# Residual codebook-quantized linear layer with LoRA, then residual per-batch expert mixing

A Trainium2 kernel in raw Bass, and a series of changes to it. Each change is traced through the code, then its result is given.

The vector engine builds group scales and sorted codebook thresholds, adds the LoRA delta that TensorE leaves in `delta_ps`, and quantizes the weight in two halves with `quantize`. TensorE turns the quantized row blocks with `turn`, and ScalarE and VectorE split the result into `m_hi` and `m_lo`. The chosen expert matrices, with one added on their diagonals, form block-diagonal `blocks`, which `make_z` applies to `x`; ScalarE and GpSimd split that into `z_hi` and `z_lo`. `product` sums three matmuls per chunk into rotating banks of `out_ps`, and ScalarE copies each bank into `out_sb`, which SP stores. Every engine runs its own instruction stream, and only hand-placed semaphores order them: `dve_step` counts vector steps, and `z_copied`, `out_copied`, `delta_used` and others guard the reuse of PSUM banks.

## The reference

~~~python
import numpy as np
import jax
import jax.numpy as jnp
def _softmax(x, axis=-1):
    return jax.nn.softmax(x, axis=axis)
def _gelu(x):
    return jax.nn.gelu(x, approximate=True)
def _silu(x):
    return jax.nn.silu(x)
def _sigmoid(x):
    return jax.nn.sigmoid(x)
def _layernorm(x, axis=-1, eps=1e-05):
    m = jnp.mean(x, axis=axis, keepdims=True)
    v = jnp.var(x, axis=axis, keepdims=True)
    return (x - m) / jnp.sqrt(v + eps)
def _scatter_add(tgt, idx, src, axis=0):
    return tgt.at[idx].add(src)
def _segment_sum(src, seg, n):
    return jax.ops.segment_sum(src, seg, n)
kernel_name = 'mk_cond_resid_d2_seqx_r8_1b612b'
def setup_inputs(seed: int=0):
    np.random.seed(seed)
    _w = jnp.asarray
    def _rec_inputs():
        import jax
        import jax.numpy as jnp
        _rk = jax.random.key(seed)
        x = -0.000125 + 0.9999 * jax.random.normal(jax.random.fold_in(_rk, 1), (64, 32, 512), jnp.float32)
        _lenS = 32 - jax.random.randint(jax.random.fold_in(_rk, 7), (64,), 0, max(1, 32 // 4) + 1, jnp.int32)
        _lenS2 = 32 - jax.random.randint(jax.random.fold_in(_rk, 8), (64,), 0, max(1, 32 // 4) + 1, jnp.int32)
        condB_codebook = -0.0625 + 0.715345 * jax.random.normal(jax.random.fold_in(_rk, 11), (64,), jnp.float32)
        itok_B_0_15 = jax.random.randint(jax.random.fold_in(_rk, 12), (64,), 0, 16, jnp.int32)
        return (x, condB_codebook, itok_B_0_15)
    x, condB_codebook, itok_B_0_15 = _rec_inputs()
    def _L0_cond_setup():
        import jax, jax.numpy as jnp
        import numpy as np
        GROUP = 128
        LORA_ALPHA = 32.0
        LORA_RANK = 64
        key = jax.random.key(seed)
        k1, k2, k3, k4 = jax.random.split(key, 4)
        O, I = (512, 512)
        x = jax.random.normal(k1, (4, 256, I), dtype=jnp.float32)
        weight = jax.random.normal(k2, (O, I), dtype=jnp.float32) * 0.02
        wg = weight.reshape(O, I // GROUP, GROUP)
        scale_log = jnp.log(jnp.clip(jnp.max(jnp.abs(wg), axis=2, keepdims=True), 1e-05))
        codebook = jnp.array([-1.0, -0.25, 0.0, 1.0], dtype=jnp.float32)
        lora_A = jax.random.normal(k3, (LORA_RANK, I), dtype=jnp.float32) * 0.02
        lora_B = jax.random.normal(k4, (O, LORA_RANK), dtype=jnp.float32) * 0.02
        return {'x': x, 'weight': weight, 'scale_log': scale_log, 'codebook': codebook, 'lora_A': lora_A, 'lora_B': lora_B}
    _L0_cond_all = _L0_cond_setup()
    _L0_cond_in = {k: v for k, v in _L0_cond_all.items() if k in ('weight', 'scale_log', 'lora_A', 'lora_B')}
    del _L0_cond_all
    def _L1_cond_setup():
        import jax, jax.numpy as jnp
        import numpy as np
        B, C, T = (64, 32, 512)
        S, D = (16, 32)
        key = jax.random.key(seed)
        k1, k2, k3 = jax.random.split(key, 3)
        x = jax.random.normal(k1, (B, C, T), dtype=jnp.float32)
        condition = jax.random.randint(k2, (B,), 0, S, dtype=jnp.int64)
        bound = float(np.sqrt(6.0 / C))
        weights = jax.random.uniform(k3, (S, C, D), dtype=jnp.float32, minval=-bound, maxval=bound)
        return {'x': x, 'condition': condition, 'weights': weights}
    _L1_cond_all = _L1_cond_setup()
    _L1_cond_in = {k: v for k, v in _L1_cond_all.items() if k in ('weights',)}
    del _L1_cond_all
    return {'x': x, 'condB_codebook': condB_codebook, 'itok_B_0_15': itok_B_0_15, 'L0_cond_weight': _L0_cond_in['weight'], 'L0_cond_scale_log': _L0_cond_in['scale_log'], 'L0_cond_lora_A': _L0_cond_in['lora_A'], 'L0_cond_lora_B': _L0_cond_in['lora_B'], 'L1_cond_weights': _L1_cond_in['weights']}
def reference(x, condB_codebook, itok_B_0_15, L0_cond_weight, L0_cond_scale_log, L0_cond_lora_A, L0_cond_lora_B, L1_cond_weights):
    import jax
    import jax.numpy as jnp
    def _L0_cond_ref(x, weight, scale_log, codebook, lora_A, lora_B):
        import jax, jax.numpy as jnp
        import numpy as np
        GROUP = 128
        LORA_ALPHA = 32.0
        LORA_RANK = 64
        O, I = weight.shape
        lora_delta = lora_B @ lora_A * (LORA_ALPHA / LORA_RANK)
        cb = codebook / jnp.clip(jnp.max(jnp.abs(codebook)), 1e-08)
        scale = jnp.exp(scale_log)
        wg = (weight + lora_delta).reshape(O, I // GROUP, GROUP)
        normalized = wg / scale
        thresholds = (cb[:-1] + cb[1:]) * 0.5
        idx = jnp.searchsorted(thresholds, normalized, side='left')
        quantized = cb[idx]
        w = jax.lax.stop_gradient(quantized - normalized) + normalized
        w_q = (w * scale).reshape(O, I)
        w_eff = w_q + lora_delta
        return x @ w_eff.T
    def _L1_cond_ref(x, condition, weights):
        import jax, jax.numpy as jnp
        import numpy as np
        B, C, T = (64, 32, 512)
        S, D = (16, 32)
        W = weights[condition]
        return jnp.einsum('bct,bcd->bdt', x, W)
    x = x + _L0_cond_ref(x, L0_cond_weight, L0_cond_scale_log, condB_codebook, L0_cond_lora_A, L0_cond_lora_B)
    x = x + _L1_cond_ref(x, itok_B_0_15, L1_cond_weights)
    return x
_drawn_inputs = setup_inputs
def setup_inputs(seed=0):
    import zlib
    import numpy as np
    out = dict(_drawn_inputs(seed))
    spreads = {}
    factors = {}
    for name, (base, spread) in spreads.items():
        noise = np.random.default_rng([zlib.crc32(name.encode()), seed]).standard_normal(out[name].shape)
        drawn = base * np.exp(spread * noise) if base else spread * noise
        out[name] = jnp.asarray(drawn.astype(out[name].dtype))
    for name, factor in factors.items():
        out[name] = (out[name] * factor).astype(out[name].dtype)
    return out
~~~

## The kernel

This version passes the check below.

~~~python
from contextlib import ExitStack
import concourse.bass as bass
from concourse import mybir
ALU = mybir.AluOpType
ACT = mybir.ActivationFunctionType
F32 = mybir.dt.float32
F32R = mybir.dt.float32r
I32 = mybir.dt.int32
AX_X = mybir.AxisListType.X
P = 128
BIG = 1.5e38
SLOTS = 8
LORA_SCALE = 32.0 / 64.0
LOG2E = 1.4426950408889634
LN2_HI = 0.693359375
LN2_LO = -2.12194440e-4
ROUND = 1.5 * 2.0 ** 23 + 127.0
EXP_COEFFS = [1 / 5040.0, 1 / 720.0, 1 / 120.0, 1 / 24.0, 1 / 6.0, 0.5, 1.0]
def build(nc, x, codebook, tokens, weight, scale_log, lora_a, lora_b, experts, out):
    B, C, T = x.shape
    O, I = weight.shape
    R = lora_a.shape[0]
    L = codebook.shape[0]
    G = scale_log.shape[1]
    NE = experts.shape[0]
    PB = P // C
    RT = B * C // P
    OC = O // P
    IC = I // P
    HALVES = 2
    HO = O // HALVES
    UH = OC // HALVES
    NB_OUT = 3
    STORES = ((4, 4, 4, 4), (4, 4, 4, 2, 1, 1))
    LT = 2
    POOL_SLOTS = (4, 0)
    KEEP_WARM = 20
    WARM_UP = 10
    Z_FIRST = (11,1,1)
    EARLY = sum(Z_FIRST)
    TURN_AT = (12,14)
    assert G == IC and T == I and L == 64
    x_rows = x.rearrange("b c t -> (b c) t").rearrange("(r p) t -> p r t", p=P)
    out_rows = out.rearrange("b c t -> (b c) t").rearrange("(r p) t -> p r t", p=P)
    picked_dram = nc.dram_tensor("picked_dram", (B, C * C), F32, kind="Internal").ap()
    with ExitStack() as ctx:
        def sb(name, shape, dt=F32):
            return ctx.enter_context(nc.sbuf_tensor(name, shape, dt))
        def bank(name, shape):
            return ctx.enter_context(nc.psum_tensor(name, shape, F32))
        def sem(name):
            return ctx.enter_context(nc.semaphore(name))
        x_sb = sb("x_sb", [P, RT, T])
        w_sb = sb("w_sb", [P, OC, I])
        la_sb = sb("la_sb", [R, I])
        lb_sb = sb("lb_sb", [P, OC, R])
        slog = sb("slog", [P, OC, G])
        cb_raw = sb("cb_raw", [P, L])
        tok_sb = sb("tok_sb", [B, 1], I32)
        picked = sb("picked", [B, C * C])
        blocks = sb("blocks", [P, RT, P])
        ident = sb("ident", [P, P])
        cb = sb("cb", [P, L])
        half_cb = sb("half_cb", [P, L])
        cbmax = sb("cbmax", [P, 2])
        tree = sb("tree", [P, L + 1])
        used = sb("used", [P, L])
        unused = sb("unused", [P, L])
        level = sb("level", [P, L])
        held = sb("held", [P, L + 1])
        step = sb("step", [P, L])
        step_up = sb("step_up", [P, L])
        key = sb("key", [P, L])
        junk = sb("junk", [P, 1 + SLOTS, L])
        top = sb("top", [P, SLOTS])
        top_step = sb("top_step", [P, SLOTS])
        base = sb("base", [P, 1])
        count = sb("count", [P, 1])
        count_i = sb("count_i", [P, 1], I32)
        warm_sb = sb("warm_sb", [P, 1])
        NSC = OC * G
        e_x = sb("e_x", [P, NSC])
        e_t = sb("e_t", [P, NSC])
        e_k = sb("e_k", [P, NSC])
        e_r = sb("e_r", [P, NSC])
        e_2k = sb("e_2k", [P, NSC])
        e_p = sb("e_p", [P, 2, NSC])
        scale = sb("scale", [P, OC, G])
        rscale = sb("rscale", [P, OC, G])
        scale_diag = sb("scale_diag", [P, UH, G, P])
        HI = UH * I
        lbt = sb("lbt", [R, O])
        norm = sb("norm", [P, HI])
        jump = sb("jump", [P, 7, HI])
        acc = sb("acc", [P, HI])
        diff = acc
        quant = w_sb
        m_hi = sb("m_hi", [P, IC, O], F32R)
        m_lo = sb("m_lo", [P, IC, O], F32R)
        z_hi = sb("z_hi", [P, RT, IC, P], F32R)
        z_lo = sb("z_lo", [P, RT, IC, P], F32R)
        z_sb = x_sb
        out_sb = x_sb
        delta_ps = bank("delta_ps", [P, UH, I])
        turn_ps = bank("turn_ps", [P, IC, P])
        z_ps = [bank(f"z_ps{i}", [P, IC, P]) for i in range(2)]
        out_ps = bank("out_ps", [P, NB_OUT, 512])
        turn_bank = [turn_ps[:] if u != 1 else out_ps[:, 2].rearrange("p (i n) -> p i n", i=IC) for u in range(OC)]
        early_z = [z_ps[0][:], z_ps[1][:]] + [out_ps[:, k].rearrange("p (i n) -> p i n", i=IC) for k in range(2)]
        def z_bank_no(r):
            return r % (4 if r < EARLY else 2)
        lora_in = sem("lora_in")
        slog_in = sem("slog_in")
        cb_in = sem("cb_in")
        tok_in = sem("tok_in")
        w_in = [sem(f"w_in{u}") for u in range(OC)]
        XD = RT // LT
        x_in = [sem(f"x_in{i}") for i in range(XD)]
        picked_in = sem("picked_in")
        blocks_clear = sem("blocks_clear")
        picked_ready = sem("picked_ready")
        pool_step = sem("pool_step")
        ident_ready = sem("ident_ready")
        blocks_ready = sem("blocks_ready")
        lbt_turned = sem("lbt_turned")
        lbt_ready = sem("lbt_ready")
        delta_ready = sem("delta_ready")
        delta_used = sem("delta_used")
        picked_out = sem("picked_out")
        scale_ready = sem("scale_ready")
        scale_diag_ready = sem("scale_diag_ready")
        jump_ready = sem("jump_ready")
        pool_sum_ready = sem("pool_sum_ready")
        quant_ready = sem("quant_ready")
        warm = sem("warm")
        z_copied = sem("z_copied")
        turned = sem("turned")
        m_hi_ready = sem("m_hi_ready")
        m_lo_ready = sem("m_lo_ready")
        z_ready = sem("z_ready")
        z_hi_ready = sem("z_hi_ready")
        z_lo_ready = sem("z_lo_ready")
        out_ready = sem("out_ready")
        out_copied = sem("out_copied")
        stored = sem("stored")
        dve_step = sem("dve_step")
        search_step = sem("search_step")
        block = ctx.enter_context(nc.Block())
        @block.sync
        def _(sp):
            sp.dma_start(tok_sb[:], tokens.rearrange("(b o) -> b o", o=1)).then_inc(tok_in, 16)
            sp.dma_start(slog[:], scale_log.rearrange("(u p) g one -> p u (g one)", p=P)).then_inc(slog_in, 16)
            sp.dma_start(lb_sb[:], lora_b.rearrange("(u p) r -> p u r", p=P)).then_inc(lora_in, 16)
            sp.dma_start(la_sb[:], lora_a).then_inc(lora_in, 16)
            def load_w(u):
                sp.dma_start(w_sb[:, u], weight[u * P:(u + 1) * P]).then_inc(w_in[u], 16)
            def load_x(i):
                rows = slice(i * LT, (i + 1) * LT)
                sp.dma_start(x_sb[:, rows], x_rows[:, rows]).then_inc(x_in[i], 16)
            load_w(0)
            load_w(1)
            load_x(0)
            sp.wait_ge(picked_ready, 1)
            sp.dma_start(picked_dram, picked[:]).then_inc(picked_out, 16)
            load_x(1)
            sp.wait_ge(picked_out, 16)
            sp.wait_ge(blocks_clear, 1)
            for q in range(PB):
                sp.dma_start(blocks[q * C:(q + 1) * C, :, q * C:(q + 1) * C],
                             picked_dram.rearrange("(r q) (c d) -> q c r d", q=PB, c=C)[q]
                             ).then_inc(blocks_ready, 16)
            for i in range(2, XD):
                load_x(i)
                if i == XD // 2:
                    load_w(2)
                    load_w(3)
            sent = 0
            for h in range(HALVES):
                r = 0
                for k in STORES[h]:
                    sent += 1
                    sp.wait_ge(out_copied, h * RT + r + k)
                    sp.dma_start(out_rows[:, r:r + k, h * HO:(h + 1) * HO],
                                 out_sb[:, r:r + k, h * HO:(h + 1) * HO]).then_inc(stored, 16)
                    r += k
            sp.wait_ge(stored, 16 * sent)
        @block.gpsimd
        def _(pool):
            nc.gpsimd.memset(ident[:], 0.0).then_inc(pool_step, 1)
            pool.wait_ge(pool_step, 1)
            nc.gpsimd.affine_select(out=ident[:], in_=ident[:], compare_op=ALU.not_equal, fill=1.0, base=0,
                                    pattern=[[-1, P]], channel_multiplier=1).then_inc(ident_ready, 1)
            pool.wait_ge(tok_in, 16)
            nc.gpsimd.indirect_dma_start(picked[:], None, experts.rearrange("e c d -> e (c d)"),
                                         bass.IndirectOffsetOnAxis(ap=tok_sb[:, 0:1], axis=0)).then_inc(picked_in, 16)
            nc.gpsimd.memset(blocks[:], 0.0).then_inc(blocks_clear, 1)
            pool.wait_ge(picked_in, 16)
            diagonal = picked[:, 0:C * C:C + 1]
            nc.gpsimd.tensor_scalar(diagonal, diagonal, 1.0, None, ALU.add).then_inc(picked_ready, 1)
            for s in range(1, POOL_SLOTS[0]):
                pool.wait_ge(jump_ready, s + 1)
                if s > 1:
                    pool.wait_ge(pool_sum_ready, s - 1)
                nc.gpsimd.tensor_tensor(jump[:, 0], jump[:, 0], jump[:, s], ALU.add).then_inc(pool_sum_ready, 1)
            for r in range(RT):
                pool.wait_ge(z_copied, r + 1)
                flat = z_hi[:, r].rearrange("p i n -> p (i n)")
                nc.gpsimd.tensor_tensor(z_lo[:, r].rearrange("p i n -> p (i n)"), z_sb[:, r],
                                        flat.bitcast(F32), ALU.subtract).then_inc(z_lo_ready, 1)
        @block.scalar
        def _(act):
            act.dma_start(cb_raw[:], codebook.rearrange("(o l) -> o l", o=1).broadcast_to([P, L])
                          ).then_inc(cb_in, 16)
            act.wait_ge(ident_ready, 1)
            nc.scalar.activation(warm_sb[:], ident[:, 0:1], ACT.Copy).then_inc(warm, 1)
            act.wait_ge(lbt_turned, 1)
            nc.scalar.activation(lbt[:], turn_ps[0:R].rearrange("p a b -> p (a b)"), ACT.Copy,
                                 scale=LORA_SCALE).then_inc(lbt_ready, 1)
            act.wait_ge(scale_ready, 1)
            for u in range(UH):
                for g in range(G):
                    nc.scalar.activation(scale_diag[:, u, g], ident[:], ACT.Copy,
                                         scale=scale[:, u, g:g + 1]).then_inc(scale_diag_ready, 1)
            def high_z(r):
                act.wait_ge(z_ready, r + 1)
                bank = early_z[z_bank_no(r)]
                nc.scalar.activation(z_hi[:, r], bank, ACT.Copy).then_inc(z_hi_ready, 1)
                nc.scalar.activation(z_sb[:, r], bank.rearrange("p i n -> p (i n)"), ACT.Copy
                                     ).then_inc(z_copied, 1)
            def high_m(u):
                act.wait_ge(turned, u + 1)
                nc.scalar.activation(m_hi[:, :, u * P:(u + 1) * P], turn_bank[u], ACT.Copy).then_inc(m_hi_ready, 1)
            def copy_out(n):
                h, r = n // RT, n % RT
                act.wait_ge(out_ready, n + 1)
                nc.scalar.activation(out_sb[:, r, h * HO:(h + 1) * HO], out_ps[:, n % NB_OUT, 0:HO],
                                     ACT.Copy).then_inc(out_copied, 1)
            for u in range(UH):
                for r in range(sum(Z_FIRST[:u]), sum(Z_FIRST[:u + 1])):
                    high_z(r)
                high_m(u)
            for r in range(sum(Z_FIRST[:UH]), EARLY):
                high_z(r)
            for r in range(RT):
                if r + EARLY < RT:
                    high_z(r + EARLY)
                copy_out(r)
                if r == TURN_AT[0]:
                    high_m(2)
                if r == TURN_AT[1]:
                    high_m(3)
            for n in range(RT, 2 * RT):
                copy_out(n)
        @block.tensor
        def _(pe):
            pe.wait_ge(ident_ready, 1)
            for _ in range(WARM_UP):
                nc.tensor.matmul(delta_ps[:, 0, 0:P], ident[:], ident[:], start=True, stop=True)
            pe.wait_ge(lora_in, 32)
            for u in range(OC):
                last = nc.tensor.transpose(turn_ps[0:R, u, :], lb_sb[:, u, :], ident[:])
            last.then_inc(lbt_turned, 1)
            def delta(u):
                if u == 0:
                    pe.wait_ge(lbt_ready, 1)
                if u == UH:
                    pe.wait_ge(delta_used, 1)
                nc.tensor.matmul(delta_ps[:, u % UH], lbt[:, u * P:(u + 1) * P], la_sb[:], start=True,
                                 stop=True).then_inc(delta_ready, 1)
            def make_z(r):
                pe.wait_ge(x_in[r // (RT // XD)], 16)
                if r == 0:
                    pe.wait_ge(blocks_ready, 16 * PB)
                before = [t for t in range(r) if z_bank_no(t) == z_bank_no(r)]
                if before:
                    pe.wait_ge(z_copied, before[-1] + 1)
                for i in range(IC):
                    last = nc.tensor.matmul(early_z[z_bank_no(r)][:, i, :], x_sb[:, r, i * P:(i + 1) * P], blocks[:, r, :],
                                            start=True, stop=True)
                last.then_inc(z_ready, 1)
            def turn(u):
                pe.wait_ge(quant_ready, u + 1)
                if u == 0:
                    pe.wait_ge(scale_diag_ready, UH * G)
                if u >= UH:
                    pe.wait_ge(m_lo_ready, u if u > UH else 1)
                own = slice(u * P, (u + 1) * P)
                for i in range(IC):
                    chunk = slice(i * P, (i + 1) * P)
                    if u >= UH:
                        last = nc.tensor.transpose(turn_bank[u][:, i, :], quant[:, u, chunk], ident[:])
                        continue
                    nc.tensor.matmul(turn_bank[u][:, i, :], quant[:, u, chunk], scale_diag[:, u, i], start=True, stop=False)
                    if i == u:
                        nc.tensor.matmul(turn_bank[u][:, i, :], ident[:], ident[:], start=False, stop=False)
                    last = nc.tensor.matmul(turn_bank[u][:, i, :], la_sb[:, chunk], lbt[:, own], start=False, stop=True)
                last.then_inc(turned, 1)
            def product(n):
                h, r = n // RT, n % RT
                if r == 0:
                    pe.wait_ge(m_hi_ready, (h + 1) * UH)
                    pe.wait_ge(m_lo_ready, (h + 1) * UH)
                if h == 0:
                    pe.wait_ge(z_hi_ready, r + 1)
                    pe.wait_ge(z_lo_ready, r + 1)
                    before = [t for t in range(EARLY) if z_bank_no(t) == 2 + n]
                    if before:
                        pe.wait_ge(z_copied, before[-1] + 1)
                if n >= NB_OUT:
                    pe.wait_ge(out_copied, n - NB_OUT + 1)
                dst = out_ps[:, n % NB_OUT, 0:HO]
                cols = slice(h * HO, (h + 1) * HO)
                k = 0
                for i in range(IC):
                    for zz, mm in ((z_lo, m_hi), (z_hi, m_lo), (z_hi, m_hi)):
                        last = nc.tensor.matmul(dst, zz[:, r, i, :], mm[:, i, cols], start=(k == 0),
                                                stop=(k == 3 * IC - 1))
                        k += 1
                last.then_inc(out_ready, 1)
            delta(0)
            delta(1)
            delta(2)
            delta(3)
            for _ in range(KEEP_WARM):
                nc.tensor.matmul(out_ps[:, 2, 0:P], ident[:], ident[:], start=True, stop=True)
            make_z(0)
            for r in range(1, Z_FIRST[0]):
                make_z(r)
            turn(0)
            for r in range(Z_FIRST[0], sum(Z_FIRST[:2])):
                make_z(r)
            turn(1)
            for r in range(sum(Z_FIRST[:UH]), EARLY):
                make_z(r)
            for r in range(RT):
                if r + EARLY < RT:
                    make_z(r + EARLY)
                product(r)
                if r == TURN_AT[0]:
                    turn(2)
                if r == TURN_AT[1]:
                    turn(3)
            for n in range(RT, 2 * RT):
                product(n)
        @block.vector
        def _(dve):
            done = [0]
            def run(ins):
                done[0] += 1
                ins.then_inc(dve_step, 1)
                return done[0]
            def need(n):
                dve.wait_ge(dve_step, n)
            V = nc.vector
            dve.wait_ge(slog_in, 16)
            s_in = slog[:].rearrange("p u g -> p (u g)")
            a = run(V.tensor_scalar(e_x[:], s_in, -87.0, 88.0, ALU.max, ALU.min))
            dve.wait_ge(cb_in, 16)
            b = run(V.tensor_reduce(cbmax[:, 0:1], cb_raw[:], AX_X, ALU.max, apply_absolute_value=True))
            need(a)
            a = run(V.tensor_scalar(e_t[:], e_x[:], LOG2E, ROUND, ALU.mult, ALU.add))
            need(b)
            b = run(V.tensor_scalar(cbmax[:, 1:2], cbmax[:, 0:1], 1e-8, None, ALU.max))
            need(a)
            a = run(V.tensor_scalar(e_k[:], e_t[:], ROUND, None, ALU.subtract))
            need(b)
            b = run(V.reciprocal(cbmax[:, 0:1], cbmax[:, 1:2]))
            need(a)
            a = run(V.scalar_tensor_tensor(e_r[:], e_k[:], -LN2_HI, e_x[:], ALU.mult, ALU.add))
            need(b)
            b = run(V.tensor_scalar(cb[:], cb_raw[:], cbmax[:, 0:1], None, ALU.mult))
            need(a)
            a = run(V.scalar_tensor_tensor(e_r[:], e_k[:], -LN2_LO, e_r[:], ALU.mult, ALU.add))
            need(b)
            b = run(V.tensor_scalar(half_cb[:], cb[:], 0.5, None, ALU.mult))
            run(V.tensor_scalar(e_2k[:].bitcast(I32), e_t[:].bitcast(I32), 23, None, ALU.logical_shift_left))
            run(V.memset(tree[:, 0:1], -BIG))
            run(V.memset(tree[:, L:L + 1], BIG))
            run(V.memset(held[:, 0:1], 0.0))
            need(b)
            b = run(V.tensor_tensor(tree[:, 1:L], half_cb[:, 0:L - 1], half_cb[:, 1:L], ALU.add))
            need(a)
            a = run(V.tensor_scalar(e_p[:, 0], e_r[:], EXP_COEFFS[0], None, ALU.mult))
            n_exp = 1
            s = L // 4
            while s >= 1:
                nodes, low, high = tree[:, s:L:2 * s], tree[:, 0:L:2 * s], tree[:, 2 * s:L + 1:2 * s]
                need(b)
                b = run(V.tensor_tensor(nodes, nodes, low, ALU.max))
                need(a)
                a = run(V.scalar_tensor_tensor(e_p[:, n_exp % 2], e_p[:, (n_exp - 1) % 2], EXP_COEFFS[n_exp],
                                               e_r[:], ALU.add, ALU.mult))
                n_exp += 1
                need(b)
                b = run(V.tensor_tensor(nodes, nodes, high, ALU.min))
                s //= 2
            while n_exp < len(EXP_COEFFS):
                need(a)
                a = run(V.scalar_tensor_tensor(e_p[:, n_exp % 2], e_p[:, (n_exp - 1) % 2], EXP_COEFFS[n_exp],
                                               e_r[:], ALU.add, ALU.mult))
                n_exp += 1
            need(b)
            b = run(V.tensor_tensor(used[:], tree[:, 0:L], tree[:, 1:L + 1], ALU.is_lt))
            need(a)
            scale_flat = scale[:].rearrange("p u g -> p (u g)")
            a = run(V.scalar_tensor_tensor(scale_flat, e_p[:, (n_exp - 1) % 2], 1.0, e_2k[:], ALU.add, ALU.mult))
            need(b)
            b = run(V.tensor_scalar(unused[:], used[:], -1.0, 1.0, ALU.mult, ALU.add))
            b2 = run(V.tensor_tensor(level[:], used[:], cb[:], ALU.mult))
            k1 = run(V.tensor_scalar(key[:], used[:], 2 * BIG, -BIG, ALU.mult, ALU.add))
            need(a)
            a = run(V.reciprocal(rscale[:].rearrange("p u g -> p (u g)"), scale_flat))
            dve.sem_inc(scale_ready, 1)
            need(b2)
            b = run(V.tensor_tensor_scan(held[:, 1:L + 1], unused[:], level[:], 0.0, ALU.mult, ALU.add))
            need(k1)
            k1 = run(V.tensor_tensor(key[:], key[:], tree[:, 0:L], ALU.min))
            need(b)
            b = run(V.tensor_tensor(step[:], held[:, 1:L + 1], held[:, 0:L], ALU.subtract))
            need(k1)
            k1 = run(V.max(top[:], key[:]))
            need(b)
            b = run(V.scalar_tensor_tensor(step_up[:], tree[:, 0:L], -BIG, step[:], ALU.is_gt, ALU.mult))
            run(V.scalar_tensor_tensor(junk[:, 0], tree[:, 0:L], -BIG, step[:], ALU.is_equal, ALU.mult,
                                       accum_out=base[:]))
            c = run(V.tensor_reduce(count[:], used[:], AX_X, ALU.add))
            need(max(k1, b))
            for s in range(SLOTS):
                slots_known = run(V.scalar_tensor_tensor(junk[:, 1 + s], key[:], top[:, s:s + 1], step_up[:],
                                                         ALU.is_equal, ALU.mult, accum_out=top_step[:, s:s + 1]))
            need(c)
            run(V.tensor_copy(count_i[:], count[:]))
            delta_flat = delta_ps[:].rearrange("p u i -> p (u i)")
            used_levels = []
            def half_of_w(h):
                return w_sb[:, h * UH:(h + 1) * UH].rearrange("p u i -> p (u i)")
            def by_scale(flat):
                return flat.rearrange("p (k i) -> p k i", i=I // G)
            def of_groups(scales, h):
                one = scales[:, h * UH:(h + 1) * UH].rearrange("p u (g o) -> p (u g) o", o=1)
                return one.broadcast_to([P, UH * G, I // G])
            def add_lora(h):
                for u in range(h * UH, (h + 1) * UH):
                    dve.wait_ge(w_in[u], 16)
                dve.wait_ge(delta_ready, (h + 1) * UH)
                return run(V.tensor_tensor(half_of_w(h), half_of_w(h), delta_flat, ALU.add))
            def normalize(h, lora_added):
                need(lora_added)
                if h == 0:
                    dve.sem_inc(delta_used, 1)
                return run(V.tensor_tensor(by_scale(norm[:]), by_scale(half_of_w(h)), of_groups(rscale, h),
                                           ALU.mult))
            def quantize(h, normalized):
                need(normalized)
                added = {}
                def place(s):
                    return s if s < 4 else 4 + (s - 4) % 3
                def step_over(s):
                    if s - 3 in added and s >= 7:
                        need(added[s - 3])
                    return V.tensor_scalar(jump[:, place(s)], norm[:], top[:, s:s + 1], top_step[:, s:s + 1],
                                           ALU.is_gt, ALU.mult)
                for s in range(POOL_SLOTS[h]):
                    step_over(s).then_inc(jump_ready, 1)
                mine = range(POOL_SLOTS[h], SLOTS)
                j = {s: run(step_over(s)) for s in mine[0:3]}
                need(j[mine[1]])
                a = run(V.scalar_tensor_tensor(acc[:], jump[:, place(mine[0])], base[:, 0:1],
                                               jump[:, place(mine[1])], ALU.add, ALU.add))
                added[mine[0]] = added[mine[1]] = a
                for s in mine[2:]:
                    if s + 1 in mine:
                        j[s + 1] = run(step_over(s + 1))
                    need(max(j[s], a))
                    a = added[s] = run(V.tensor_tensor(acc[:], acc[:], jump[:, place(s)], ALU.add))
                if h == 0:
                    need(slots_known + 1)
                    used_levels.append(dve.value_load(count_i[0:1, 0:1], min_val=1, max_val=L))
                if POOL_SLOTS[h]:
                    need(a)
                    dve.wait_ge(pool_sum_ready, POOL_SLOTS[h] - 1)
                    a = run(V.tensor_tensor(acc[:], acc[:], jump[:, 0], ALU.add))
                need(a)
                with dve.If(used_levels[0] > SLOTS + 1):
                    first = h * (2 * L + 1)
                    V.memset(acc[:], 0.0).then_inc(search_step, 1)
                    with dve.Fori(0, L) as k:
                        V.tensor_scalar(jump[:, 0], norm[:], tree[:, bass.ds(k, 1)], step[:, bass.ds(k, 1)],
                                        ALU.is_gt, ALU.mult).then_inc(search_step, 1)
                        dve.wait_ge(search_step, k * 2 + (first + 2))
                        V.tensor_tensor(acc[:], acc[:], jump[:, 0], ALU.add).then_inc(search_step, 1)
                        dve.wait_ge(search_step, k * 2 + (first + 3))
                if h == 0:
                    for u in range(UH):
                        cols = slice(u * I, (u + 1) * I)
                        n = run(V.tensor_tensor(diff[:, cols], acc[:, cols], norm[:, cols], ALU.subtract))
                        need(n)
                        V.tensor_tensor(quant[:, u], diff[:, cols], norm[:, cols], ALU.add).then_inc(quant_ready, 1)
                    return
                n = run(V.tensor_tensor(diff[:], acc[:], norm[:], ALU.subtract))
                need(n)
                n = run(V.tensor_tensor(acc[:], diff[:], norm[:], ALU.add))
                need(n)
                n = run(V.tensor_tensor(by_scale(norm[:]), by_scale(acc[:]), of_groups(scale, h), ALU.mult))
                need(n)
                for v in range(UH):
                    u = h * UH + v
                    n = run(V.tensor_tensor(quant[:, u], norm[:, v * I:(v + 1) * I], delta_ps[:, v], ALU.add))
                    need(n)
                    own = quant[:, u, u * P:(u + 1) * P]
                    V.tensor_tensor(own, own, ident[:], ALU.add).then_inc(quant_ready, 1)
            def low_m(u):
                dve.wait_ge(m_hi_ready, u + 1)
                cols = slice(u * P, (u + 1) * P)
                V.tensor_tensor(m_lo[:, :, cols], turn_bank[u], m_hi[:, :, cols].bitcast(F32),
                                ALU.subtract).then_inc(m_lo_ready, 1)
            quantize(0, normalize(0, add_lora(0)))
            lora_added = add_lora(1)
            low_m(0)
            normalized = normalize(1, lora_added)
            low_m(1)
            quantize(1, normalized)
            low_m(2)
            low_m(3)
INPUTS = ["x", "condB_codebook", "itok_B_0_15", "L0_cond_weight", "L0_cond_scale_log", "L0_cond_lora_A",
          "L0_cond_lora_B", "L1_cond_weights"]
def kernel(**inputs):
    import numpy as np
    import concourse.bacc as bacc
    from concourse.bass_utils import run_bass_kernel_spmd
    nc = bacc.Bacc("TRN2", target_bir_lowering=False, num_devices=1)
    arrays, args = {}, []
    for name in INPUTS:
        a = np.ascontiguousarray(inputs[name])
        arrays[f"in_{name}"] = a
        args.append(nc.dram_tensor(f"in_{name}", a.shape, mybir.dt.from_np(a.dtype), kind="ExternalInput").ap())
    shape = inputs["x"].shape
    args.append(nc.dram_tensor("out_0", shape, F32, kind="ExternalOutput").ap())
    build(nc, *args)
    r = run_bass_kernel_spmd(nc, [arrays], core_ids=[0])
    return r.results[0]["out_0"]
~~~

## The check

Each version is built for the chip and then run in the instruction-level simulator with its race detector on. The run must end, and the outputs must be finite and agree with the reference within bounds. A version can fail by a data race (a PSUM bank conflict among them), a semaphore race, a deadlock, NaN or inf, wrong values, a read of memory that it has not written, or a refusal by the build. The simulator fills memory that was never written with NaN and refuses most reads of bytes that still belong to an earlier tile.

## Change 1, to the kernel above

~~~diff
--- before.py
+++ after.py
@@ -34,7 +34,7 @@
     STORES = ((4, 4, 4, 4), (4, 4, 4, 2, 1, 1))
     LT = 2
     POOL_SLOTS = (4, 0)
-    KEEP_WARM = 20
+    KEEP_WARM = (4, 6)
     WARM_UP = 10
     Z_FIRST = (11,1,1)
     EARLY = sum(Z_FIRST)
@@ -319,9 +319,11 @@
                 last.then_inc(out_ready, 1)
             delta(0)
             delta(1)
+            for _ in range(KEEP_WARM[0]):
+                nc.tensor.matmul(out_ps[:, 2, 0:P], ident[:], ident[:], start=True, stop=True)
             delta(2)
             delta(3)
-            for _ in range(KEEP_WARM):
+            for _ in range(KEEP_WARM[1]):
                 nc.tensor.matmul(out_ps[:, 2, 0:P], ident[:], ident[:], start=True, stop=True)
             make_z(0)
             for r in range(1, Z_FIRST[0]):
@@ -424,12 +426,6 @@
             run(V.scalar_tensor_tensor(junk[:, 0], tree[:, 0:L], -BIG, step[:], ALU.is_equal, ALU.mult,
                                        accum_out=base[:]))
             c = run(V.tensor_reduce(count[:], used[:], AX_X, ALU.add))
-            need(max(k1, b))
-            for s in range(SLOTS):
-                slots_known = run(V.scalar_tensor_tensor(junk[:, 1 + s], key[:], top[:, s:s + 1], step_up[:],
-                                                         ALU.is_equal, ALU.mult, accum_out=top_step[:, s:s + 1]))
-            need(c)
-            run(V.tensor_copy(count_i[:], count[:]))
             delta_flat = delta_ps[:].rearrange("p u i -> p (u i)")
             used_levels = []
             def half_of_w(h):
@@ -446,8 +442,6 @@
                 return run(V.tensor_tensor(half_of_w(h), half_of_w(h), delta_flat, ALU.add))
             def normalize(h, lora_added):
                 need(lora_added)
-                if h == 0:
-                    dve.sem_inc(delta_used, 1)
                 return run(V.tensor_tensor(by_scale(norm[:]), by_scale(half_of_w(h)), of_groups(rscale, h),
                                            ALU.mult))
             def quantize(h, normalized):
@@ -474,7 +468,7 @@
                     need(max(j[s], a))
                     a = added[s] = run(V.tensor_tensor(acc[:], acc[:], jump[:, place(s)], ALU.add))
                 if h == 0:
-                    need(slots_known + 1)
+                    need(levels_counted)
                     used_levels.append(dve.value_load(count_i[0:1, 0:1], min_val=1, max_val=L))
                 if POOL_SLOTS[h]:
                     need(a)
@@ -514,7 +508,18 @@
                 cols = slice(u * P, (u + 1) * P)
                 V.tensor_tensor(m_lo[:, :, cols], turn_bank[u], m_hi[:, :, cols].bitcast(F32),
                                 ALU.subtract).then_inc(m_lo_ready, 1)
-            quantize(0, normalize(0, add_lora(0)))
+            lora_added = add_lora(0)
+            need(max(k1, b))
+            for s in range(SLOTS):
+                slots_known = run(V.scalar_tensor_tensor(junk[:, 1 + s], key[:], top[:, s:s + 1], step_up[:],
+                                                         ALU.is_equal, ALU.mult, accum_out=top_step[:, s:s + 1]))
+                if s == 0:
+                    need(lora_added)
+                    dve.sem_inc(delta_used, 1)
+            normalized = normalize(0, lora_added)
+            need(c)
+            levels_counted = run(V.tensor_copy(count_i[:], count[:]))
+            quantize(0, normalized)
             lora_added = add_lora(1)
             low_m(0)
             normalized = normalize(1, lora_added)
~~~

The change splits the `KEEP_WARM` matmuls around `delta(2)` and `delta(3)`, moves the `top_step` loop and the `count_i` copy behind `add_lora(0)`, and raises `delta_used` inside that loop. Two things are to be checked: whether `delta_used` rises only after `add_lora(0)` has finished reading `delta_ps`, and whether `top_step` and `count_i` are complete before `quantize(0, normalized)` reads them.

`c` is vector step 45, so the add in `add_lora(0)` is step 46 and the loop's pass `s == 0` is step 47. After that pass stand `need(lora_added)` and then `dve.sem_inc(delta_used, 1)`. The PSUM page of the Trainium skill calls VectorE's queue strict FIFO, so `dve_step` at 46 means that the add has read `delta_ps`. `delta(2)` is held by `pe.wait_ge(delta_used, 1)`, and `delta(3)` follows it on TensorE. The four warming matmuls now in front of `delta(2)` write `out_ps[:, 2]`, a bank outside `delta_ps`. The increment follows the read.

The eight passes of the `top_step` loop are steps 47 to 54, `normalize(0, lora_added)` is step 55, and the copy into `count_i` is step 56, issued after `need(c)`. `quantize` begins with `need(normalized)`, a wait for 55, ahead of every `step_over` that reads `top_step`. `need(levels_counted)` waits for 56 ahead of `value_load`. Both buffers are complete when they are read.

Verdict: it passes the check.

Result: the version passed the check.

## Change 2, on top of change 1

~~~diff
--- before.py
+++ after.py
@@ -34,7 +34,7 @@
     STORES = ((4, 4, 4, 4), (4, 4, 4, 2, 1, 1))
     LT = 2
     POOL_SLOTS = (4, 0)
-    KEEP_WARM = (4, 6)
+    KEEP_WARM = 20
     WARM_UP = 10
     Z_FIRST = (11,1,1)
     EARLY = sum(Z_FIRST)
@@ -319,11 +319,9 @@
                 last.then_inc(out_ready, 1)
             delta(0)
             delta(1)
-            for _ in range(KEEP_WARM[0]):
-                nc.tensor.matmul(out_ps[:, 2, 0:P], ident[:], ident[:], start=True, stop=True)
             delta(2)
             delta(3)
-            for _ in range(KEEP_WARM[1]):
+            for _ in range(KEEP_WARM):
                 nc.tensor.matmul(out_ps[:, 2, 0:P], ident[:], ident[:], start=True, stop=True)
             make_z(0)
             for r in range(1, Z_FIRST[0]):
@@ -468,7 +466,7 @@
                     need(max(j[s], a))
                     a = added[s] = run(V.tensor_tensor(acc[:], acc[:], jump[:, place(s)], ALU.add))
                 if h == 0:
-                    need(levels_counted)
+                    need(slots_known + 1)
                     used_levels.append(dve.value_load(count_i[0:1, 0:1], min_val=1, max_val=L))
                 if POOL_SLOTS[h]:
                     need(a)
~~~

The change puts all 20 `KEEP_WARM` matmuls back behind `delta(3)` and makes the wait ahead of `value_load` use `slots_known + 1` in place of `levels_counted`. Two things are to be checked: whether the copy into `count_i` has completed when `value_load` reads it, and whether the warming writes to `out_ps[:, 2]` finish before `turn(1)` uses that bank.

The `top_step` loop takes vector steps 47 to 54, so `slots_known` is 54 and `slots_known + 1` is 55, the step of `normalize(0, lora_added)`. The copy into `count_i` is step 56, one later than this wait names. Inside `quantize(0, normalized)` the slots 4, 5 and 6 are steps 57 to 59, the first sum is 60, slot 7 is 61 and the sum for `s == 6` is 62. The pass `s == 7` runs `need(max(j[s], a))`, a wait for 62, before the code reaches `value_load`. Only 62 counted steps have been issued at that wait, so the count needs all of them, step 56 included. The copy is complete.

All 20 warming matmuls write `out_ps[:, 2]` on TensorE, and `turn(1)` writes the same bank from the same engine further down its stream. Matmuls start and complete in program order, so the warming writes land first. The first matmul of `turn(1)` carries `start=True` and overwrites. No other engine reads that bank until `turned` reaches 2.

Verdict: it passes the check.

Result: the version passed the check.

## Change 3, on top of change 2

~~~diff
--- before.py
+++ after.py
@@ -38,7 +38,7 @@
     WARM_UP = 10
     Z_FIRST = (11,1,1)
     EARLY = sum(Z_FIRST)
-    TURN_AT = (12,14)
+    TURN_AT = (13,15)
     assert G == IC and T == I and L == 64
     x_rows = x.rearrange("b c t -> (b c) t").rearrange("(r p) t -> p r t", p=P)
     out_rows = out.rearrange("b c t -> (b c) t").rearrange("(r p) t -> p r t", p=P)
@@ -440,6 +440,8 @@
                 return run(V.tensor_tensor(half_of_w(h), half_of_w(h), delta_flat, ALU.add))
             def normalize(h, lora_added):
                 need(lora_added)
+                if h == 0:
+                    dve.sem_inc(delta_used, 1)
                 return run(V.tensor_tensor(by_scale(norm[:]), by_scale(half_of_w(h)), of_groups(rscale, h),
                                            ALU.mult))
             def quantize(h, normalized):
~~~

The change moves `TURN_AT` to (13,15) and adds an increment of `delta_used` in `normalize` beside the one in the `top_step` loop. Two things are to be checked: whether the wait on `delta_used` in `delta(2)` keeps its meaning with two increments, and whether `turn(2)`, `turn(3)`, `high_m` and `low_m` can all proceed in the order that the new `TURN_AT` gives.

`delta_used` has one waiter, `pe.wait_ge(delta_used, 1)` in `delta(2)`. The first increment stands in the `top_step` loop after `need(lora_added)`, and the second in `normalize` after another `need(lora_added)`. Both come after step 46, the read of `delta_ps` in `add_lora(0)`. The first one satisfies the threshold of 1, and the second raises the value to 2, which no line waits for. The wait keeps its meaning.

On TensorE `turn(2)` follows `product(13)` and `turn(3)` follows `product(15)`. On ScalarE `high_m(2)` follows `copy_out(13)` and `high_m(3)` follows `copy_out(15)`. `turn(2)` needs `quant_ready` at 3, which the vector engine supplies after `low_m(1)` without any `product`. `high_m(2)` then lets `low_m(2)` raise `m_lo_ready` to 3, the value `turn(3)` waits for. Meanwhile `product(14)` and `product(15)` need `out_copied` at 12 and 13, from copies ahead of `high_m(2)`, and z rows 14 and 15, whose `make_z` and `high_z` come ahead of `product(2)` and `copy_out(2)`. `turn(3)`, `high_m(3)` and `low_m(3)` bring both counts to 4 for `product(16)`. No circle arises.

Verdict: it passes the check.

Result: the version passed the check.

## Change 4, on top of change 1

~~~diff
--- before.py
+++ after.py
@@ -34,11 +34,11 @@
     STORES = ((4, 4, 4, 4), (4, 4, 4, 2, 1, 1))
     LT = 2
     POOL_SLOTS = (4, 0)
-    KEEP_WARM = (4, 6)
+    KEEP_WARM = (8,8)
     WARM_UP = 10
-    Z_FIRST = (11,1,1)
+    Z_FIRST = (14,1,1)
     EARLY = sum(Z_FIRST)
-    TURN_AT = (12,14)
+    TURN_AT = (13,15)
     assert G == IC and T == I and L == 64
     x_rows = x.rearrange("b c t -> (b c) t").rearrange("(r p) t -> p r t", p=P)
     out_rows = out.rearrange("b c t -> (b c) t").rearrange("(r p) t -> p r t", p=P)
@@ -442,6 +442,8 @@
                 return run(V.tensor_tensor(half_of_w(h), half_of_w(h), delta_flat, ALU.add))
             def normalize(h, lora_added):
                 need(lora_added)
+                if h == 0:
+                    dve.sem_inc(delta_used, 1)
                 return run(V.tensor_tensor(by_scale(norm[:]), by_scale(half_of_w(h)), of_groups(rscale, h),
                                            ALU.mult))
             def quantize(h, normalized):
@@ -468,7 +470,7 @@
                     need(max(j[s], a))
                     a = added[s] = run(V.tensor_tensor(acc[:], acc[:], jump[:, place(s)], ALU.add))
                 if h == 0:
-                    need(levels_counted)
+                    need(slots_known + 1)
                     used_levels.append(dve.value_load(count_i[0:1, 0:1], min_val=1, max_val=L))
                 if POOL_SLOTS[h]:
                     need(a)
~~~

The change sets `KEEP_WARM` to (8,8), `Z_FIRST` to (14,1,1) and `TURN_AT` to (13,15), increments `delta_used` again in `normalize`, and waits for `slots_known + 1` before `value_load`. Two things are to be checked: whether `count_i` is written before `value_load` reads it, and whether with `EARLY` at 16 the `out_ps` banks are drained before `product(0)` and `product(1)` write them.

The copy into `count_i` is vector step 56, and `slots_known + 1` is 54 + 1 = 55, the step of `normalize`. Ahead of `value_load`, `quantize(0, normalized)` also issues steps 57 to 62, and the pass `s == 7` waits with `need(max(j[s], a))` for 62. A count of 62 includes step 56, so `count_i` is written. Both increments of `delta_used` stand after `need(lora_added)`, and the only wait asks for 1.

With `EARLY` at 16 every `make_z(r)` uses bank number `r % 4`, where 2 and 3 are `out_ps[:, 0]` and `out_ps[:, 1]`. For `product(0)` the list `before` ends at 14, giving a wait for `z_copied` of 15. For `product(1)` it ends at 15, giving 16. `high_z` raises `z_copied` with its second read of the bank, so both banks are drained.

ScalarE runs `high_z(0)` to `high_z(13)`, `high_m(0)`, `high_z(14)`, `high_m(1)`, `high_z(15)`, the same turns that TensorE takes with `make_z` and `turn`. Neither engine waits for a later item.

Verdict: it passes the check.

Result: the version passed the check.

## Change 5, on top of change 4

~~~diff
--- before.py
+++ after.py
@@ -36,7 +36,7 @@
     POOL_SLOTS = (4, 0)
     KEEP_WARM = (8,8)
     WARM_UP = 10
-    Z_FIRST = (14,1,1)
+    Z_FIRST = (13,1,1)
     EARLY = sum(Z_FIRST)
     TURN_AT = (13,15)
     assert G == IC and T == I and L == 64
@@ -442,8 +442,6 @@
                 return run(V.tensor_tensor(half_of_w(h), half_of_w(h), delta_flat, ALU.add))
             def normalize(h, lora_added):
                 need(lora_added)
-                if h == 0:
-                    dve.sem_inc(delta_used, 1)
                 return run(V.tensor_tensor(by_scale(norm[:]), by_scale(half_of_w(h)), of_groups(rscale, h),
                                            ALU.mult))
             def quantize(h, normalized):
@@ -470,7 +468,7 @@
                     need(max(j[s], a))
                     a = added[s] = run(V.tensor_tensor(acc[:], acc[:], jump[:, place(s)], ALU.add))
                 if h == 0:
-                    need(slots_known + 1)
+                    need(levels_counted)
                     used_levels.append(dve.value_load(count_i[0:1, 0:1], min_val=1, max_val=L))
                 if POOL_SLOTS[h]:
                     need(a)
~~~

The change sets `Z_FIRST` to (13,1,1), removes the `delta_used` increment from `normalize`, and waits for `levels_counted` before `value_load`. Two things are to be checked: whether `make_z(15)`, now outside `EARLY`, waits for the last reader of its `z_ps` bank, and whether the remaining `delta_used` increment comes after `add_lora(0)` has read `delta_ps`.

`EARLY` is 13 + 1 + 1 = 15, so `z_bank_no(15)` is 15 % 2 = 1, which is `z_ps[1]`. The earlier users of bank number 1 are rows 1, 5, 9 and 13, because rows below 15 are taken modulo 4. `before[-1]` is 13, and `make_z(15)` waits for `z_copied` of 14. That increment sits on the second ScalarE read in `high_z(13)`, so the bank has been read out. `high_z(13)` stands between `high_m(0)` and `high_m(1)` on ScalarE, and `turn(0)` and `make_z(13)`, which it needs, are issued earlier on TensorE. `product(0)` and `product(1)` wait for 15 and 12 copies, for rows 14 and 11.

The remaining `dve.sem_inc(delta_used, 1)` stands in the `top_step` loop directly after `need(lora_added)`. `lora_added` is vector step 46, the add that reads both banks of `delta_ps`, and VectorE's queue is strict FIFO. `delta(2)` asks for one increment and receives it after that read. `need(levels_counted)` waits for step 56, the copy into `count_i`, ahead of `value_load`.

Verdict: it passes the check.

Result: the version passed the check.

## Change 6, on top of change 1

~~~diff
--- before.py
+++ after.py
@@ -34,7 +34,7 @@
     STORES = ((4, 4, 4, 4), (4, 4, 4, 2, 1, 1))
     LT = 2
     POOL_SLOTS = (4, 0)
-    KEEP_WARM = (4, 6)
+    KEEP_WARM = (4,6)
     WARM_UP = 10
     Z_FIRST = (11,1,1)
     EARLY = sum(Z_FIRST)
@@ -319,6 +319,8 @@
                 last.then_inc(out_ready, 1)
             delta(0)
             delta(1)
+            delta(2)
+            delta(3)
             for _ in range(KEEP_WARM[0]):
                 nc.tensor.matmul(out_ps[:, 2, 0:P], ident[:], ident[:], start=True, stop=True)
             delta(2)
~~~

The change adds calls of `delta(2)` and `delta(3)` ahead of the first `KEEP_WARM` group and keeps the later calls. Two things are to be checked: whether every write of `delta_ps` is finished when `delta_ready` lets `add_lora(1)` read it, and whether the one `delta_used` increment orders all the `delta(2)` and `delta(3)` calls behind `add_lora(0)`.

Each call of `delta` raises `delta_ready` by one. `delta(0)` and `delta(1)` bring it to 2, the added pair to 4, and after four warming matmuls the later pair brings it to 6. `add_lora(1)` waits for `(h + 1) * UH`, which is 4. That count is already there after the added pair, while the later `delta(2)` and `delta(3)` may still be outstanding. The later `delta(2)` writes `delta_ps[:, 0]`, and the add in `add_lora(1)` reads `delta_flat`, which covers that bank. `quantize(0, normalized)` waits only for vector and GpSimd counts, and `low_m(0)`, with its wait on `m_hi_ready`, comes after `add_lora(1)`. No line orders this read after that write.

Both calls of `delta(2)` wait for `delta_used` of 1, raised after `need(lora_added)`, so all four matmuls stay behind `add_lora(0)`. That wait says nothing about `add_lora(1)`. The later pair rewrites the same values, but the PSUM page of the Trainium skill makes any simultaneous access by two engines to one bank and quadrant an error that can corrupt the read. The bank is raced.

Verdict: it fails with a data race.

Result: the version failed with a data race.

~~~text
PsumBankConflict: PSUM bank conflict (core 0): DVE READ(delta_ps) and the earlier PE WRITE(delta_ps) both use PSUM bank 0, partitions 0-31, and nothing orders them: the earlier instruction is PE instruction #23 and engine DVE is only synchronized with PE instructions through #18. Two engines may not access one 2048-byte PSUM bank within the same 32-partition quadrant at the same time, reads included and whether or not their bytes overlap (here partitions 0-127 on PE and 0-127 on DVE): the bank is one single-ported RAM per partition and the hardware does not arbitrate. On trn2 the NEFF runs to completion and NRT reports TRAINIUM_NC_ERROR_TYPE_PSUM_COLLISION (NRT_EXEC_COMPLETED_WITH_ERR, code 1004), a colliding read can return corrupted data and a colliding Activation or DVE write is mostly dropped; measured for every pairing of a PE write, an Activation read or write and a DVE read or write in one block, clean across quadrants and across banks. Order the two with a semaphore wait, or put them on different banks. (neuron-cc's scheduler fences such pairs, in a pass concourse does not run; Tile serializes the accesses to each PSUM bank.)
[cut]
~~~

## Change 7, on top of change 1

This one passes the check and is taken as given; a later change starts from it.

~~~diff
--- before.py
+++ after.py
@@ -34,7 +34,7 @@
     STORES = ((4, 4, 4, 4), (4, 4, 4, 2, 1, 1))
     LT = 2
     POOL_SLOTS = (4, 0)
-    KEEP_WARM = (4, 6)
+    KEEP_WARM = (4,6)
     WARM_UP = 10
     Z_FIRST = (11,1,1)
     EARLY = sum(Z_FIRST)
~~~

## Change 8, on top of change 4

~~~diff
--- before.py
+++ after.py
@@ -36,9 +36,9 @@
     POOL_SLOTS = (4, 0)
     KEEP_WARM = (8,8)
     WARM_UP = 10
-    Z_FIRST = (14,1,1)
+    Z_FIRST = (12,2,1)
     EARLY = sum(Z_FIRST)
-    TURN_AT = (13,15)
+    TURN_AT = (12,14)
     assert G == IC and T == I and L == 64
     x_rows = x.rearrange("b c t -> (b c) t").rearrange("(r p) t -> p r t", p=P)
     out_rows = out.rearrange("b c t -> (b c) t").rearrange("(r p) t -> p r t", p=P)
@@ -442,8 +442,6 @@
                 return run(V.tensor_tensor(half_of_w(h), half_of_w(h), delta_flat, ALU.add))
             def normalize(h, lora_added):
                 need(lora_added)
-                if h == 0:
-                    dve.sem_inc(delta_used, 1)
                 return run(V.tensor_tensor(by_scale(norm[:]), by_scale(half_of_w(h)), of_groups(rscale, h),
                                            ALU.mult))
             def quantize(h, normalized):
~~~

The change sets `Z_FIRST` to (12,2,1) and `TURN_AT` to (12,14), and removes the `delta_used` increment from `normalize`. Two things are to be checked: whether `make_z` and `product` wait for the right `z_copied` counts with `EARLY` at 15, and whether the copy into `count_i` is complete when `value_load` runs behind the wait for `slots_known + 1`.

`EARLY` is 12 + 2 + 1 = 15. `make_z(12)`, `make_z(13)` and `make_z(14)` reuse the banks of rows 8, 9 and 10 and wait for `z_copied` of 9, 10 and 11. `make_z(15)` uses bank number 15 % 2 = 1, last used by row 13, and waits for 14. `product(0)` writes `out_ps[:, 0]`, last used by row 14, and waits for 15. `product(1)` writes `out_ps[:, 1]`, last used by row 11, and waits for 12. Each count is raised by the second ScalarE read of the bank, so every wait names the last reader. ScalarE runs rows 12 and 13 between `high_m(0)` and `high_m(1)`, where TensorE has them between `turn(0)` and `turn(1)`.

The copy into `count_i` is vector step 56, and `slots_known + 1` is 55. `need(max(j[s], a))` in pass `s == 7` of `quantize(0, normalized)` has waited for 62 ahead of that line, and 62 includes 56. The copy is complete when `value_load` runs. The remaining `delta_used` increment follows `need(lora_added)`, and `delta(2)` asks for 1.

Verdict: it passes the check.

Result: the version passed the check.

## Change 9, on top of change 7

~~~diff
--- before.py
+++ after.py
@@ -34,11 +34,11 @@
     STORES = ((4, 4, 4, 4), (4, 4, 4, 2, 1, 1))
     LT = 2
     POOL_SLOTS = (4, 0)
-    KEEP_WARM = (4,6)
+    KEEP_WARM = (6,8)
     WARM_UP = 10
     Z_FIRST = (11,1,1)
     EARLY = sum(Z_FIRST)
-    TURN_AT = (12,14)
+    TURN_AT = (13,15)
     assert G == IC and T == I and L == 64
     x_rows = x.rearrange("b c t -> (b c) t").rearrange("(r p) t -> p r t", p=P)
     out_rows = out.rearrange("b c t -> (b c) t").rearrange("(r p) t -> p r t", p=P)
~~~

The change sets `KEEP_WARM` to (6,8) and `TURN_AT` to (13,15). Two things are to be checked: whether `turn(3)` and `high_m(3)`, now at the last `r` of the first pass, come before the `product` calls that wait for `m_hi_ready` and `m_lo_ready` of 4, and whether the warming matmuls on `out_ps[:, 2]` touch no live data.

In the first pass TensorE runs `turn(2)` after `product(13)` and `turn(3)` after `product(15)`, and the first `product` that asks for `m_hi_ready` and `m_lo_ready` of 4 is `product(16)`, after the loop. ScalarE runs `high_m(3)` after `copy_out(15)`, ahead of `copy_out(16)`. `turn(3)` needs `quant_ready` of 4 and `m_lo_ready` of 3. The latter comes from `low_m(2)`, which needs `high_m(2)`, placed after `copy_out(13)`. `product(14)` and `product(15)` need `out_copied` of 12 and 13, both ahead of `high_m(2)`. `low_m(3)` raises the last count, so `product(16)` is released.

The 14 warming matmuls write `out_ps[:, 2, 0:P]` before any `make_z`, and the early banks taken from `out_ps` are 0 and 1. The first real data in bank 2 comes from `turn(1)`, later on the same engine, whose matmuls complete in program order and begin with `start=True`. `high_m(1)`, `low_m(1)` and the copies of `product(2)` read the bank after that. No live data is touched.

Verdict: it passes the check.

Result: the version passed the check.
